# A change to a kernel

A Trainium2 kernel in raw Bass. Each change is traced through the code before it is run; then its result is given, and at the end why.

## The kernel

This version passes the check below. Parts that the changes do not touch are left out, as marked.

~~~python
from contextlib import ExitStack
import numpy as np
import concourse.bass as bass
from concourse import mybir
F32 = mybir.dt.float32
F32R = mybir.dt.float32r
I32 = mybir.dt.int32
U32 = mybir.dt.uint32
ALU = mybir.AluOpType
ACT = mybir.ActivationFunctionType
AX_X = mybir.AxisListType.X
P = 128
# ... lines 13 to 18 left out
def build(nc, x, adj, Wl, bl, Ws, bs, Wr, br, ln_w, ln_b,
          enc_w, enc_b, sw_w, sw_b, w1, b1, w2, b2, out):
    B, S, D = x.shape
    L = Wl.shape[0]
    C = D // P
    E, _, R = w1.shape
    TOKENS = B * S
    T = 2
    TILE = T * P
    TILES = TOKENS // TILE + E
    CAP = TOKENS + TILE
    TAIL = E * CAP
    WORDS = D + 4
    SCALE, SHIFT, PROB, ID = D, D + 1, D + 2, D + 3
    BATCH = 4
    RING = 8
# ... lines 35 to 39 left out
    with ctx:
        def sb(name, shape, dt=F32, where=ctx):
            return where.enter_context(nc.sbuf_tensor(name, shape, dt))
        def sem(name):
            return ctx.enter_context(nc.semaphore(name))
# ... lines 45 to 47 left out
        bank = [ctx.enter_context(nc.psum_tensor(f"bank{k}", [P, 512], F32)) for k in range(8)]
        ident = sb("ident", [P, P])
        ident_r = sb("ident_r", [P, P], F32R)
        w1_all = sb("w1_all", [P, E, C, R])
        w2_top = sb("w2_top", [P, E, D], F32R)
        w2_bottom = sb("w2_bottom", [P, E, D], F32R)
        b1_col = sb("b1_col", [P, E])
        tile_row = sb("tile_row", [1, TILES], I32)
        expert_words = sb("expert_words", [1, TILES // RING], I32)
        again = sb("again", [P, TILES, T], I32)
# ... lines 58 to 72 left out
        with gnn_ctx:
# ... lines 74 to 81 left out
            def ring_sb(n, name, shape, dt=F32):
                return [sb(f"{name}{k}", shape, dt, gnn_ctx) for k in range(n)]
# ... lines 84 to 108 left out
            rows = sb("rows", [P, RING, WORDS], F32, gnn_ctx)
# ... lines 110 to 126 left out
            earlier = sb("earlier", [P, P], F32, gnn_ctx)
# ... lines 128 to 199 left out
            PART = P // BATCH
# ... lines 201 to 278 left out
            with nc.Block() as block:
                @block.sync
                def _(sp):
# ... lines 282 to 293 left out
                    def step(i, key):
                        if known(i + 3, 0, key + 3):
                            load_x(i + 3, (key + 3) % 2)
                        if known(i + 1, 0, key + 1):
                            load_adj(i + 1, (key + 1) % ADJS)
                        if known(i - LAG, 1, key):
                            load_residual(i - LAG)
# ... lines 301 to 339 left out
                def _(pe):
                    def turn_h(v, n):
# ... lines 342 to 348 left out
                        rows = h0 if l == 0 else h1[key % 2]
                        for c in range(C):
                            last = pe.transpose(hT_bank[:, c * P:(c + 1) * P], rows[:, c * P:(c + 1) * P], ident[:])
                        last.then_inc(hT_done, 1)
                    def project(o, l, m, k):
                        for c in range(C):
# ... lines 355 to 357 left out
                            last = pe.matmul(o, lo, w_hi(l, m, c), start=False, stop=(c == C - 1), skip_group_check=True)
                        return last
                    def own_products(u, n, k):
# ... lines 361 to 364 left out
                        for c in range(C):
# ... lines 366 to 369 left out
                            last = pe.matmul(own_bank[:], lo, own_w_hi, start=False, stop=(c == C - 1), skip_group_check=True)
# ... lines 371 to 419 left out
                    def logits(s, k, n):
                        pe.wait_ge(route_made, 1)
                        pe.wait_ge(hThi_ready, n)
                        for c in range(C):
                            for t in range(BATCH):
                                last = pe.matmul(logit_rows_of[t * PART:(t + 1) * PART, :], route_w[:, c, :],
# ... lines 426 to 446 left out
                    def make_router():
                        pe.wait_ge(const_in, 16 * CONST_LOADS)
                        for c in range(C):
                            last = pe.transpose(setup_bank[0:R, c * P:(c + 1) * P], enc_in[:, c, :], ident[:])
# ... lines 451 to 457 left out
                    def turn_weights(l):
                        pe.wait_ge(wt_in[l], 16 * 3)
                        for m in range(3):
                            for dc in range(C):
# ... lines 462 to 464 left out
                                for oc in range(C):
                                    last = pe.transpose(weight_banks[n % 3][:, oc * P:(oc + 1) * P],
# ... lines 467 to 476 left out
                    def step(i, key):
                        for half, u, _, v, t in slots(i, key):
                            n = passed(i)
                            if u:
                                n, odd = number(u, half)
                                project_left(u, n, odd)
                                project_right(u, n, odd)
                            turning = half == 1 and sample(i, key, TURN_LAG)
                            routed = half == 0 and sample(i, key, LOGIT_LAG)
                            counted = half == 1 and batch_end(i, key, PLACE_LAG)
                            scored = half == 1 and batch_end(i, key, LOGIT_LAG)
                            if routed:
                                pe.wait_ge(x1T_copied, routed[0] + 1)
                                if routed[1] % BATCH == BATCH - 1:
                                    logits(*routed, n + 2 if t else UNITS)
                            if counted:
                                places(*counted, n, u)
                            if turning:
                                turn_x1_first(*turning, n)
                            if scored:
                                turn_logits(*scored, n)
                            if u:
                                turn_delta(n)
                            if turning:
                                turn_x1_last(*turning, n + 2 if t else UNITS)
                            if t:
                                turn_h(t, n + 2)
                            if v:
                                own_products(v, n + 1, 1 - odd)
                            if u:
                                aggregate(n, odd)
                            if u and isinstance(i, int) and i == 0:
                                make_router()
# ... lines 510 to 530 left out
                def _(act):
# ... lines 532 to 572 left out
                    def high_right(n):
                        act.wait_ge(right_done, n + 1)
                        act.copy(right_hi[:], right_bank[:, 0:D]).then_inc(righthi_ready, 1)
                    def high_deltaT(n):
# ... lines 577 to 579 left out
                        act.copy(turned_hi[:], turned_bank[:, TURNED]).then_inc(deltaThi_ready, 1)
                    def take_logits(s, k):
# ... lines 582 to 584 left out
                        act.copy(logit_rows[:], logit_rows_of).then_inc(rows_taken, BATCH)
# ... lines 586 to 600 left out
                    def copy_x1T(s, k, n):
# ... lines 602 to 606 left out
                        act.copy(x1T[:, k % BATCH, 0:2 * P], turned_bank[:, TURNED_X1]).then_inc(x1T_copied, 1)
# ... lines 608 to 613 left out
                    def split_w2(e, copy):
                        if copy == 0:
# ... lines 616 to 618 left out
                            act.copy(w2_spare_top[e % 2][R:P, :], w2_top[R:P, e, :].bitcast(F32)).then_inc(w2_spare_made, 1)
# ... lines 620 to 624 left out
                        else:
                            act.wait_ge(w2_spare_made, 2 * (e + 1))
                            act.copy(w2_bottom[0:LOW, e, :], w2_bottom[0:LOW, e, :].bitcast(F32)).then_inc(w2_high_made, 1)
                    def high_weights(l):
                        for m in range(3):
                            for dc in range(C):
                                n = (l * 3 + m) * C + dc
                                act.wait_ge(wT_done, n + 1)
                                act.copy(w_hi(l, m, dc), weight_banks[n % 3][:, 0:D]).then_inc(wT_hi_made, 1)
                    def step(i, key):
                        for half, u, _, v, t in slots(i, key):
                            n = passed(i)
                            finished = half == 1 and sample(i, key, LAG + 1)
                            turned_over = half == 0 and sample(i, key, LOGIT_LAG)
                            routed = half == 0 and batch_end(i, key, LOGIT_LAG)
                            compared = half == 0 and batch_end(i, key, CHOICE_LAG)
                            if u:
                                n, odd = number(u, half)
                                seed_left(u, n)
                                seed_right(u, n)
                            if turned_over:
                                copy_x1T(*turned_over, n)
                            if u:
                                exponentials(n, odd)
                                if half == (0 if isinstance(i, int) and i < LAG else 1) and known(i + 2, 0, key + 2):
                                    normalise_x(i + 2, key % 2)
                                self_term(n, odd)
                            if v:
                                seed_own(v, n + 1, 1 - odd)
                            if w2_turn(i, half):
                                split_w2(*w2_turn(i, half))
                            if u:
                                high_left(n)
                            if finished:
                                relu(finished[0])
                            if u:
                                high_right(n)
                                high_deltaT(n)
                            if t:
                                copy_hT(n + 2, odd, t[1], routed)
                            elif routed:
                                take_logits(*routed)
                            if compared:
                                route_odds(compared[0])
# ... lines 669 to 683 left out
                def _(dve):
# ... lines 685 to 701 left out
                    def masked_sums(u, n, odd):
# ... lines 703 to 710 left out
                        dve.tensor_tensor_reduce(delta[:], score_bank[:, EXPO], adj_in[key % ADJS][:], 1.0, 0.0,
                                                 ALU.mult, ALU.add, sum_all[odd][:]).then_inc(delta_ready, 1)
                        dve.wait_ge(delta_ready, n + 1)
                        dve.tensor_tensor_reduce(diagonal[:], delta[:], ident[:], 1.0, 0.0,
                                                 ALU.mult, ALU.add, sum_own[odd][:]).then_inc(own_ready, 1)
                    def denominator(n, odd):
# ... lines 717 to 719 left out
                        dve.tensor_scalar(denom[odd][:], exp_sum[odd][:], DENOM_EPS, sum_all[odd][:, 0:1],
                                          ALU.mult, ALU.add).then_inc(denom_done, 1)
# ... lines 722 to 729 left out
                    def centre(w, n, odd):
                        dve.wait_ge(stats_done, n + 1)
                        o = ctx_banks[odd][:, 0:D]
                        dve.scalar_tensor_tensor(o, o, mv[odd][:, 0:1], gamma[:, w[1], :],
                                                 ALU.subtract, ALU.mult).then_inc(centred, 1)
                    def scale_shift(w, n, odd):
# ... lines 736 to 746 left out
                        dve.scalar_tensor_tensor(o, ctx_banks[odd][:, 0:D], out_scale[odd][:, 0:1], beta[:, l, :],
                                                 ALU.mult, ALU.add).then_inc(tail_done, 1)
# ... lines 749 to 756 left out
                    def low_deltaT(n):
# ... lines 758 to 760 left out
                        dve.tensor_tensor(turned_lo[:], turned_bank[:, TURNED], turned_hi[:].bitcast(F32),
                                          ALU.subtract).then_inc(deltaTlo_ready, 1)
                    def residual(s, k):
                        dve.wait_ge(relu_done, s + 1)
                        dve.wait_ge(xres_loaded, 16 * (s + 1))
                        if not isinstance(s, int) or s >= RING:
                            dve.wait_ge(scattered[k], 16 // RING * (s - k))
                        dve.tensor_tensor(rows[:, k, 0:D], tail_out[:], x_res[:], ALU.add).then_inc(x1_ready, 1)
                    def low_weights(l):
                        for m in range(3):
                            for dc in range(C):
                                n = (l * 3 + m) * C + dc
                                dve.wait_ge(wT_hi_made, n + 1)
                                dve.tensor_tensor(w_lo(l, m, dc), weight_banks[n % 3][:, 0:D],
                                                  w_hi(l, m, dc).bitcast(F32), ALU.subtract).then_inc(wT_lo_made, 1)
                    def x1_stats(s, k):
# ... lines 777 to 779 left out
                        dve.bn_stats(x1_bn[:], rows[:, k, 0:D]).then_inc(x1_bn_done, 1)
# ... lines 781 to 785 left out
                    def read_logits(s, k):
                        first = k - (BATCH - 1)
# ... lines 788 to 798 left out
                    def compare_logits(s):
# ... lines 800 to 805 left out
                        dve.tensor_tensor(below[:], neg_logits[:], lowest[:].unsqueeze(2).broadcast_to([P, BATCH, E]),
                                          ALU.subtract).then_inc(below_ready, BATCH)
                    def weigh(s, k):
                        first = k - (BATCH - 1)
                        dve.wait_ge(odds_ready, s + 1)
                        dve.tensor_reduce(odds_sum[:], odds[:], AX_X, ALU.add).then_inc(odds_sum_done, BATCH)
# ... lines 812 to 818 left out
                        dve.reciprocal(rows[:, first:first + BATCH, PROB], odds_sum[:]).then_inc(prob_ready, BATCH)
# ... lines 820 to 834 left out
                    def number_rows(s, k):
                        first = k - (BATCH - 1)
# ... lines 837 to 839 left out
                        dve.tensor_copy(row_words[:, first:first + BATCH, ID], ids[:]).then_inc(ids_done, BATCH)
                        dve.wait_ge(ids_done, s + 1)
                        dve.tensor_scalar(ids[:], ids[:], float(BATCH * P), None, ALU.add).then_inc(ids_moved, BATCH)
                    def destinations(s, k):
                        first = k - (BATCH - 1)
# ... lines 845 to 848 left out
                        dve.tensor_reduce(dest[:], placed[:], AX_X, ALU.add).then_inc(dest_done, BATCH)
                        dve.wait_ge(dest_done, s + 1)
                        dve.tensor_copy(dest_words[:, first:first + BATCH], dest[:]).then_inc(dest_ready, BATCH)
# ... lines 852 to 861 left out
                    def tile_table():
# ... lines 863 to 865 left out
                        dve.tensor_tensor(o["held"], ends_of[0:TILES, :], o["bases"], ALU.subtract).then_inc(table, 1)
                        dve.tensor_copy(o["ends"][:, 0:E], ends_of[0:TILES, :]).then_inc(table, 1)
# ... lines 868 to 871 left out
                        dve.tensor_scalar(o["rounded"], o["rough"], ROUNDER, None, ALU.add).then_inc(table, 1)
                        dve.wait_ge(table, 4)
                        dve.tensor_scalar(o["tiles_of"], o["rounded"], ROUNDER, None, ALU.subtract).then_inc(table, 1)
# ... lines 875 to 879 left out
                        dve.tensor_reduce(o["tiles_upto"], o["lower_tiles"], AX_X, ALU.add).then_inc(table, 1)
# ... lines 881 to 884 left out
                        dve.tensor_reduce(o["expert"], o["behind"], AX_X, ALU.add).then_inc(table, 1)
# ... lines 886 to 893 left out
                        dve.scalar_tensor_tensor(o["in_expert"], o["skip"], -float(TILE), o["straight"],
                                                 ALU.mult, ALU.add).then_inc(table, 1)
                        dve.wait_ge(table, 11)
                        dve.tensor_reduce(o["end"], o["own_end"], AX_X, ALU.add).then_inc(table, 1)
                        dve.wait_ge(table, 12)
                        dve.scalar_tensor_tensor(o["in_buckets"], o["expert"], float(CAP), o["in_expert"],
                                                 ALU.mult, ALU.add).then_inc(table, 1)
# ... lines 901 to 904 left out
                        dve.tensor_tensor(o["twice"], o["in_buckets"], o["row"], ALU.subtract).then_inc(table, 1)
# ... lines 906 to 909 left out
                        dve.tensor_reduce(experts_by_word[:], placed_experts[:].rearrange("a (b k) -> a b k", k=RING),
                                          AX_X, ALU.add).then_inc(table, 1)
# ... lines 912 to 919 left out
                    def constants():
                        for k in range(2):
                            dve.memset(own_seed[:, :, SLOT[k]], 0.0).then_inc(seed_cleared, 1)
                        dve.memset(w2_bottom[R:P, :, :].bitcast(F32), 0.0).then_inc(w2_cleared, 1)
# ... lines 924 to 932 left out
                        dve.tensor_copy(ident_r[:], ident[:]).then_inc(ident_r_made, 1)
                    def centre_encoder():
                        turned_enc = setup_bank[0:R, 0:C * P]
                        dve.wait_ge(encT_done, 1)
                        dve.tensor_reduce(enc_sum[:], turned_enc, AX_X, ALU.add).then_inc(enc_summed, 1)
# ... lines 938 to 940 left out
                        dve.tensor_scalar(encT[:], turned_enc.rearrange("r (c p) -> r c p", c=C), enc_mean[:, 0:1], None,
                                          ALU.subtract).then_inc(encT_made, 1)
# ... lines 943 to 951 left out
                    def step(i, key):
                        for half, u, w, v, _ in slots(i, key):
# ... lines 954 to 960 left out
                            if half == 0 and isinstance(i, int) and i < LAG:
# ... lines 962 to 983 left out
                            if half == 0 and known(i + 2, 0, key + 2) and not (isinstance(i, int) and i < LAG):
# ... lines 985 to 1006 left out
                    assert C == 3
# ... lines 1008 to 1014 left out
                    def first_steps(i, key):
                        step(i, key)
                        if isinstance(i, int) and i == 0:
                            dve.wait_ge(filled, 1)
                            dve.wait_ge(const_in, 16 * CONST_LOADS)
                            dve.tensor_scalar(encb_wide[:], ones[0:R, :], encb_col[:, 0:1], None, ALU.mult
# ... lines 1021 to 1026 left out
                def _(pool):
                    def split_hT(n, odd, l):
                        pool.wait_ge(hThi_ready, n + 1)
                        if not isinstance(n, int) or n > 1:
                            pool.wait_ge(right_done, n - 1)
                        pool.tensor_tensor(own_lo[:, l, :, SLOT[odd]], hT[:].rearrange("p (c t) -> p c t", c=C),
                                           own_hi[:, l, :, SLOT[odd]].bitcast(F32), ALU.subtract).then_inc(hTlo_ready, 1)
                    def x1_scale(s, k):
# ... lines 1035 to 1038 left out
                        pool.tensor_scalar(x1_t[:], x1_mv[:, 1:2], LN_INPUT_EPS, None, ALU.add).then_inc(x1_eps_added, 1)
                        pool.wait_ge(x1_eps_added, s + 1)
                        pool.tensor_tensor(rows[:, k, SCALE:SCALE + 1], x1_t[:], minus_half[:, 0:1], ALU.pow
# ... lines 1042 to 1044 left out
                        pool.tensor_scalar(rows[:, k, SHIFT:SHIFT + 1], x1_mv[:, 0:1], rows[:, k, SCALE:SCALE + 1], -1.0,
                                           ALU.mult, ALU.mult).then_inc(x1_scale_ready, 1)
                    def count(s, k):
# ... lines 1048 to 1057 left out
                        pool.tensor_tensor(now[:, 1:5, :], one_hot[:], carry.unsqueeze(1).broadcast_to([P, BATCH, E]),
                                           ALU.add).then_inc(first_added, BATCH)
                        pool.wait_ge(first_added, s + 1)
                        pool.tensor_tensor(now[:, 2:5, :], now[:, 2:5, :], one_hot[:, 0:3, :], ALU.add
                                           ).then_inc(second_added, BATCH)
                        pool.wait_ge(second_added, s + 1)
                        pool.tensor_tensor(now[:, 3:5, :], now[:, 3:5, :], one_hot[:, 0:2, :], ALU.add
                                           ).then_inc(third_added, BATCH)
                        pool.wait_ge(third_added, s + 1)
                        pool.tensor_tensor(now[:, 4:5, :], now[:, 4:5, :], one_hot[:, 0:1, :], ALU.add
                                           ).then_inc(counts_ready, BATCH)
                    def scatter(s, slot):
                        pool.wait_ge(dest_ready, s + 1)
                        pool.nop(nofuse=True)
                        pool.indirect_dma_start(
                            buckets, bass.IndirectOffsetOnAxis(ap=dest_words[:, slot:slot + 1].bitcast(U32), axis=0),
                            rows[:, slot, :], None
# ... lines 1075 to 1091 left out
                    def square_denominator(n, odd):
                        pool.wait_ge(denom_done, n + 1)
                        if not isinstance(n, int) or n > 1:
# ... lines 1095 to 1098 left out
                    def layer_scale(n, odd):
                        pool.wait_ge(stats_done, n + 1)
                        pool.wait_ge(denomsq_done, n + 1)
                        pool.tensor_tensor(var_e[odd][:], mv[odd][:, 1:2], denom_sq[odd][:], ALU.add
                                           ).then_inc(eps_added, 1)
                        pool.wait_ge(eps_added, n + 1)
                        if not isinstance(n, int) or n > 1:
# ... lines 1106 to 1108 left out
                    def x_scale(s):
# ... lines 1110 to 1113 left out
                        pool.tensor_scalar(ln1_t[:], ln1_mv[:, 1:2], LN_INPUT_EPS, None, ALU.add
# ... lines 1115 to 1122 left out
                    def step(i, key):
                        for half, u, w, _, t in slots(i, key):
                            if half == 0 and isinstance(i, int) and i < LAG:
                                x_scale(i + 2)
                            if w:
                                layer_scale(*number(w, 1 - half))
                            if u:
                                n, odd = number(u, half)
                                square_denominator(n, odd)
                            measured = half == 1 and sample(i, key, TURN_LAG)
                            chosen = half == 0 and batch_end(i, key, PLACE_LAG)
                            if chosen:
                                count(*chosen)
                            for s, k, slot in leaving(i, key, half):
                                scatter(s, slot)
                            if u:
                                cut_high(n)
                                cut_low(n)
                            if half == 0 and known(i + 2, 0, key + 2) and not (isinstance(i, int) and i < LAG):
                                x_scale(i + 2)
                            if measured:
                                x1_scale(*measured)
                            if t:
                                split_hT(n + 2, odd, t[1])
                    pool.memset(minus_half[:], -0.5)
                    pool.memset(ident[:], 0.0).then_inc(zeroed, 1)
                    pool.wait_ge(zeroed, 1)
                    pool.nop(nofuse=True)
                    pool.affine_select(out=ident[:], in_=ident[:], compare_op=ALU.not_equal, fill=1.0,
# ... lines 1152 to 1167 left out
                    pool.iota(ids[:], pattern=[[P, BATCH]], base=0, channel_multiplier=1,
                              allow_small_or_imprecise_dtypes=True).then_inc(ids_made, 1)
                    pool.wait_ge(pads_cleared, 1)
                    pool.iota(pads[:].bitcast(I32)[:, :, ID], pattern=[[1, T]], base=TOKENS, channel_multiplier=T
                              ).then_inc(pads_made, 1)
                    for name, pattern, base, by_partition in (
                            ("bases", [[CAP, E]], FRONT, 0), ("experts", [[1, E + 1]], 0, 0), ("number", [[1, 1]], 0, 1),
                            ("straight", [[1, 1]], FRONT, TILE), ("lower", [[1, E], [-1, E]], 0, 0), ("position", [[1, T]], 0, T)):
                        pool.iota(per_tile[name][:], pattern=pattern, base=base, channel_multiplier=by_partition,
                                  allow_small_or_imprecise_dtypes=True).then_inc(row_consts, 1)
                    pool.wait_ge(row_consts, 6)
                    pool.nop(nofuse=True)
                    pool.tensor_scalar(per_tile["lower"][:], per_tile["lower"][:], 0.0, None, ALU.is_ge
                                       ).then_inc(route_consts_made, 1)
                    steps(pool, step)
        ffn_ctx = ExitStack()
# ... lines 1184 to 1234 stand in the diff
                        sp.wait_ge(scattered[k], 16 * (B // RING))
# ... lines 1236 to 1376 stand in the diff
                    for k in range(GELUS):
                        for row in (HIGH, LOW):
                            dve.memset(gelu_bottom[k][row:row + 1, :].bitcast(F32), 1.0).then_inc(ones_set, 1)
# ... lines 1380 to 1395 stand in the diff
                            pool.nop(nofuse=True)
# ... lines 1397 to 1409 stand in the diff
_INS = ["x", "adj", "L0_gnn_Wl", "L0_gnn_bl", "L0_gnn_Ws", "L0_gnn_bs", "L0_gnn_Wr", "L0_gnn_br",
        "L0_gnn_ln_w", "L0_gnn_ln_b", "L0_ffn_enc_w", "L0_ffn_enc_b", "L0_ffn_sw_w", "L0_ffn_sw_b",
        "L0_ffn_w1", "L0_ffn_b1", "L0_ffn_w2", "L0_ffn_b2"]
_OUTS = [((128, 128, 384), "float32")]
def kernel(**inputs):
    import numpy as _np
    import concourse.bacc as _bacc
    from concourse import mybir as _mybir
    from concourse.bass_utils import run_bass_kernel_spmd as _run
    nc = _bacc.Bacc("TRN2", target_bir_lowering=False, num_devices=1)
    arrays, args = {}, []
    for name in _INS:
        a = _np.ascontiguousarray(inputs[name])
        arrays[f"in_{name}_dram"] = a
        args.append(nc.dram_tensor(f"in_{name}_dram", a.shape, _mybir.dt.from_np(a.dtype), kind="ExternalInput").ap())
    for i, (shape, dtype) in enumerate(_OUTS):
# ... lines 1426 to 1431 left out
~~~

## The check

Each version is built for the chip and then run in the instruction-level simulator with its race detector on. The run must end, and the outputs must be finite and agree with the reference within bounds. A version can fail by a data race, a semaphore race, a deadlock, NaN or inf, wrong values, a read of memory that it has not written, or a refusal by the build. The simulator fills memory that was never written with NaN and refuses most reads of bytes that still belong to an earlier tile.

## Change 1, to the kernel above

~~~diff
--- before.py
+++ after.py
@@ -1184,51 +1184,52 @@
         with ffn_ctx:
             def ring_sb(n, name, shape, dt=F32):
                 return [sb(f"{name}{k}", shape, dt, ffn_ctx) for k in range(n)]
-            OUT_RING = 4
-            tok = ring_sb(RING, "tok", [P, T, WORDS])
-            n2_rows = ring_sb(2, "n2_rows", [P, T, D])
+            OUT_RING, HELD = 4, 12
+            assert TILES % HELD == 0
+            tok = ring_sb(HELD, "tok", [P, T, WORDS])
+            n2_rows = ring_sb(3, "n2_rows", [P, T, D])
             n2T = ring_sb(2, "n2T", [P, C, TILE])
-            w1_pick = ring_sb(2, "w1_pick", [P, C, 2, R])
-            b1_pick = ring_sb(2, "b1_pick", [P, 1])
+            w1_pick = ring_sb(3, "w1_pick", [P, C, 2, R])
+            b1_pick = ring_sb(3, "b1_pick", [P, 1])
             gelu_out = ring_sb(2, "gelu_out", [P, TILE])
             gelu_top = ring_sb(4, "gelu_top", [P, TILE], F32R)
             gelu_bottom = ring_sb(4, "gelu_bottom", [P, TILE], F32R)
             out_rows = ring_sb(OUT_RING, "out_rows", [P, T, D])
-            row_ids = ring_sb(RING, "row_ids", [P, T], I32)
-            tok_loaded = [sem(f"tok_loaded{k}") for k in range(RING)]
+            row_ids = ring_sb(HELD, "row_ids", [P, T], I32)
+            tok_loaded = [sem(f"tok_loaded{k}") for k in range(HELD)]
             stored = [sem(f"stored{k}") for k in range(OUT_RING)]
             ids_kept = sem("ids_kept")
             ones_set = sem("ones_set")
-            n2_act_ready, n2_dve_ready, turned, first_copied, last_copied = map(sem, (
-                "n2_act_ready", "n2_dve_ready", "turned", "first_copied", "last_copied"))
-            w1_picked, b1_picked, hidden_done, gelu_ready, gelu_top_ready, gelu_bottom_ready = map(sem, (
-                "w1_picked", "b1_picked", "hidden_done", "gelu_ready", "gelu_top_ready", "gelu_bottom_ready"))
-            y_done, y_ready = sem("y_done"), sem("y_ready")
-            turn_banks = ((bank[0], bank[1]), (bank[2], bank[3]))
-            hidden_banks = (bank[4], bank[5])
-            y_banks = (bank[6], bank[7])
-            OUTPUT, GELUS, DEPTH = 4, 4, 5
+            n2_act_ready, n2_dve_ready, first_copied, last_copied = map(sem, (
+                "n2_act_ready", "n2_dve_ready", "first_copied", "last_copied"))
+            w1_picked, b1_picked, gelu_ready, gelu_top_ready, gelu_bottom_ready = map(sem, (
+                "w1_picked", "b1_picked", "gelu_ready", "gelu_top_ready", "gelu_bottom_ready"))
+            products_done, y_ready = sem("products_done"), sem("y_ready")
+            first_banks, last_bank = (bank[0], bank[1]), bank[2]
+            hidden_banks = (bank[3][:, 0:TILE], bank[4][:, 0:TILE])
+            y_banks = (bank[5], bank[6], bank[7])
+            PICK, TURN, COPY, HIDDEN, GELU, SPLIT, OUTPUT, DEPTH = 1, 1, 2, 3, 4, 5, 6, 7
+            GELUS = 4
             def tiles(eng, step):
                 for i in range(TILES + DEPTH):
-                    step(i, i % RING)
+                    step(i)
             def read_words(eng):
                 return [eng.value_load(expert_words[0:1, b:b + 1], min_val=0, max_val=(1 << BITS * RING) - 1)
                         for b in range(TILES // RING)]
             def expert_in(words, j):
                 return (words[j // RING] >> (BITS * (j % RING))) & (E - 1)
             def there(j):
-                return not isinstance(j, int) or 0 <= j < TILES
-            def past(j, n):
-                return not isinstance(j, int) or j >= n
+                return 0 <= j < TILES
             with nc.Block() as block:
                 @block.sync
                 def _(sp):
-                    def load(j, k):
+                    def load(j):
+                        k = j % HELD
                         row = sp.value_load(tile_row[0:1, j:j + 1], min_val=0, max_val=TAIL)
-                        if past(j, RING):
-                            sp.wait_ge(y_ready, T * (j - RING) + T)
+                        if j >= HELD:
+                            sp.wait_ge(y_ready, T * (j - HELD) + T)
                             sp.nop(nofuse=True)
-                            sp.wait_ge(ids_kept, j - RING + 1)
+                            sp.wait_ge(ids_kept, j - HELD + 1)
                         sp.dma_start(tok[k][:], buckets[bass.ds(row, TILE), :].rearrange("(p t) w -> p t w", t=T)
                                      ).then_inc(tok_loaded[k], 16)
                     for k in range(RING):
@@ -1236,141 +1237,147 @@
                     sp.wait_ge(pads_stored, 16 * (E + 1))
                     sp.wait_ge(tiles_ready, 1)
                     for j in range(TILES):
-                        load(j, j % RING)
+                        load(j)
                     for k in range(OUT_RING):
                         sp.wait_ge(stored[k], 16 * T * (TILES // OUT_RING))
                 @block.tensor
                 def _(pe):
-                    def turn(j, k):
+                    def turn(j):
                         pe.wait_ge(n2_act_ready, j + 1)
                         pe.wait_ge(n2_dve_ready, j + 1)
-                        if past(j, 2):
+                        if j >= 2:
                             pe.wait_ge(first_copied, j - 1)
-                            pe.wait_ge(last_copied, j - 1)
-                        first, last_bank = turn_banks[k % 2]
                         for c in range(C):
-                            o = first[:, c * TILE:(c + 1) * TILE] if c < 2 else last_bank[:, 0:TILE]
+                            if c == 2 and j >= 1:
+                                pe.wait_ge(last_copied, j)
+                            o = first_banks[j % 2][:, c * TILE:(c + 1) * TILE] if c < 2 else last_bank[:, 0:TILE]
                             for t in range(T):
                                 last = pe.transpose(o[:, t * P:(t + 1) * P],
-                                                    n2_rows[k % 2][:, t, c * P:(c + 1) * P], ident[:])
-                        last.then_inc(turned, 1)
-                    def hidden(j, k):
+                                                    n2_rows[j % 3][:, t, c * P:(c + 1) * P], ident[:])
+                        return last
+                    def hidden(j):
                         pe.wait_ge(w1_picked, j + 1)
                         pe.wait_ge(first_copied, j + 1)
                         pe.wait_ge(last_copied, j + 1)
-                        if past(j, 2):
+                        if j >= 2:
                             pe.wait_ge(gelu_ready, j - 1)
-                        o = hidden_banks[k % 2][:, 0:TILE]
                         for c in range(C):
-                            last = pe.matmul(o, w1_pick[k % 2][:, c, :, :].rearrange("p h r -> p (h r)"),
-                                             n2T[k % 2][:, c, :], start=(c == 0), stop=(c == C - 1))
-                        last.then_inc(hidden_done, 1)
-                    def output(j, k):
+                            last = pe.matmul(hidden_banks[j % 2], w1_pick[j % 3][:, c, :, :].rearrange("p h r -> p (h r)"),
+                                             n2T[j % 2][:, c, :], start=(c == 0), stop=(c == C - 1))
+                        return last
+                    def output(j):
                         e = expert_in(words, j)
                         pe.wait_ge(gelu_top_ready, j + 1)
                         pe.wait_ge(gelu_bottom_ready, j + 1)
                         for t in range(T):
-                            if past(j, 1):
-                                pe.wait_ge(y_ready, T * (j - 1) + t + 1)
-                            o, rows = y_banks[t][:, 0:D], slice(t * P, (t + 1) * P)
-                            pe.matmul(o, gelu_top[k % GELUS][:, rows], w2_top[:, e, :], start=True, stop=False)
-                            pe.matmul(o, gelu_bottom[k % GELUS][:, rows], w2_bottom[:, e, :], start=False, stop=True
-                                      ).then_inc(y_done, 1)
-                    def step(i, k):
-                        if there(i - 1):
-                            turn(i - 1, k - 1)
-                        if there(i - 2):
-                            hidden(i - 2, k - 2)
+                            n = T * j + t
+                            if n >= 3:
+                                pe.wait_ge(y_ready, n - 2)
+                            o, rows = y_banks[n % 3][:, 0:D], slice(t * P, (t + 1) * P)
+                            pe.matmul(o, gelu_top[j % GELUS][:, rows], w2_top[:, e, :], start=True, stop=False)
+                            last = pe.matmul(o, gelu_bottom[j % GELUS][:, rows], w2_bottom[:, e, :], start=False, stop=True)
+                        return last
+                    def step(i):
+                        if there(i - HIDDEN):
+                            last = hidden(i - HIDDEN)
+                        if there(i - TURN):
+                            last = turn(i - TURN)
                         if there(i - OUTPUT):
-                            output(i - OUTPUT, (k - OUTPUT) % RING)
+                            last = output(i - OUTPUT)
+                        if TURN <= i < TILES + OUTPUT:
+                            last.then_inc(products_done, 1)
                     pe.wait_ge(tiles_ready, 2)
                     words = read_words(pe)
                     pe.wait_ge(ones_set, 3 * GELUS)
                     tiles(pe, step)
                 @block.scalar
                 def _(act):
-                    def normalise(j, k):
-                        act.wait_ge(tok_loaded[k], 16 // RING * (j - k) + 16)
-                        if past(j, 2):
-                            act.wait_ge(turned, j - 1)
-                        act.activation(n2_rows[k % 2][:, 0, :], tok[k][:, 0, 0:D], ACT.Identity,
+                    def normalise(j):
+                        k = j % HELD
+                        act.wait_ge(tok_loaded[k], 16 * (j // HELD) + 16)
+                        if j >= 3:
+                            act.wait_ge(products_done, j - 3 + TURN)
+                        act.activation(n2_rows[j % 3][:, 0, :], tok[k][:, 0, 0:D], ACT.Identity,
                                        bias=tok[k][:, 0, SHIFT:SHIFT + 1], scale=tok[k][:, 0, SCALE:SCALE + 1]
                                        ).then_inc(n2_act_ready, 1)
-                    def pick_w1(j, k):
+                    def pick_w1(j):
                         e = expert_in(words, j)
-                        if past(j, 2):
-                            act.wait_ge(hidden_done, j - 1)
-                        act.copy(w1_pick[k % 2][:], w1_all[:, e, :, :].unsqueeze(2).broadcast_to([P, C, 2, R])
+                        if j >= 3:
+                            act.wait_ge(products_done, j - 3 + HIDDEN)
+                        act.copy(w1_pick[j % 3][:], w1_all[:, e, :, :].unsqueeze(2).broadcast_to([P, C, 2, R])
                                  ).then_inc(w1_picked, 1)
-                        if past(j, 2):
-                            act.wait_ge(gelu_ready, j - 1)
-                        act.copy(b1_pick[k % 2][:], b1_col[:, bass.ds(e, 1)]).then_inc(b1_picked, 1)
-                    def copy_first(j, k):
-                        act.wait_ge(turned, j + 1)
-                        if past(j, 2):
-                            act.wait_ge(hidden_done, j - 1)
-                        act.copy(n2T[k % 2][:, 0:2, :].rearrange("p c t -> p (c t)"), turn_banks[k % 2][0][:, 0:2 * TILE]
+                        if j >= 3:
+                            act.wait_ge(gelu_ready, j - 2)
+                        act.copy(b1_pick[j % 3][:], b1_col[:, bass.ds(e, 1)]).then_inc(b1_picked, 1)
+                    def copy_first(j):
+                        act.wait_ge(products_done, j + TURN)
+                        if j >= 2:
+                            act.wait_ge(products_done, j - 2 + HIDDEN)
+                        act.copy(n2T[j % 2][:, 0:2, :].rearrange("p c t -> p (c t)"), first_banks[j % 2][:, 0:2 * TILE]
                                  ).then_inc(first_copied, 1)
-                    def gelu(j, k):
-                        act.wait_ge(hidden_done, j + 1)
+                    def gelu(j):
+                        act.wait_ge(products_done, j + HIDDEN)
                         act.wait_ge(b1_picked, j + 1)
-                        if past(j, 2):
+                        if j >= 2:
                             act.wait_ge(gelu_top_ready, j - 1)
                             act.wait_ge(gelu_bottom_ready, j - 1)
-                        act.activation(gelu_out[k % 2][:], hidden_banks[k % 2][:, 0:TILE], ACT.Gelu,
-                                       bias=b1_pick[k % 2][:, 0:1]).then_inc(gelu_ready, 1)
-                    def step(i, k):
+                        act.activation(gelu_out[j % 2][:], hidden_banks[j % 2], ACT.Gelu,
+                                       bias=b1_pick[j % 3][:, 0:1]).then_inc(gelu_ready, 1)
+                    def step(i):
+                        if there(i - COPY):
+                            copy_first(i - COPY)
+                        if there(i - GELU):
+                            gelu(i - GELU)
                         if there(i):
-                            normalise(i, k)
-                        if there(i - 1):
-                            pick_w1(i - 1, k - 1)
-                            copy_first(i - 1, k - 1)
-                        if there(i - 2):
-                            gelu(i - 2, k - 2)
+                            normalise(i)
+                        if there(i - PICK):
+                            pick_w1(i - PICK)
                     act.wait_ge(tiles_ready, 2)
                     words = read_words(act)
                     tiles(act, step)
                 @block.vector
                 def _(dve):
-                    def normalise(j, k):
-                        dve.wait_ge(tok_loaded[k], 16 // RING * (j - k) + 16)
-                        if past(j, 2):
-                            dve.wait_ge(turned, j - 1)
-                        dve.tensor_scalar(n2_rows[k % 2][:, 1, :], tok[k][:, 1, 0:D], tok[k][:, 1, SCALE:SCALE + 1],
+                    def normalise(j):
+                        k = j % HELD
+                        dve.wait_ge(tok_loaded[k], 16 * (j // HELD) + 16)
+                        if j >= 3:
+                            dve.wait_ge(products_done, j - 3 + TURN)
+                        dve.tensor_scalar(n2_rows[j % 3][:, 1, :], tok[k][:, 1, 0:D], tok[k][:, 1, SCALE:SCALE + 1],
                                           tok[k][:, 1, SHIFT:SHIFT + 1], ALU.mult, ALU.add).then_inc(n2_dve_ready, 1)
-                    def copy_last(j, k):
-                        dve.wait_ge(turned, j + 1)
-                        if past(j, 2):
-                            dve.wait_ge(hidden_done, j - 1)
-                        dve.tensor_copy(n2T[k % 2][:, 2, :], turn_banks[k % 2][1][:, 0:TILE]).then_inc(last_copied, 1)
-                    def gelu_high(j, k):
+                    def copy_last(j):
+                        dve.wait_ge(products_done, j + TURN)
+                        if j >= 2:
+                            dve.wait_ge(products_done, j - 2 + HIDDEN)
+                        dve.tensor_copy(n2T[j % 2][:, 2, :], last_bank[:, 0:TILE]).then_inc(last_copied, 1)
+                    def gelu_high(j):
                         dve.wait_ge(gelu_ready, j + 1)
-                        if past(j, GELUS):
-                            dve.wait_ge(y_done, T * (j - GELUS) + T)
-                        dve.tensor_copy(gelu_top[k % GELUS][:], gelu_out[k % 2][:]).then_inc(gelu_top_ready, 1)
-                    def gelu_low(j, k):
+                        if j >= GELUS:
+                            dve.wait_ge(products_done, j - GELUS + OUTPUT)
+                        dve.tensor_copy(gelu_top[j % GELUS][:], gelu_out[j % 2][:]).then_inc(gelu_top_ready, 1)
+                    def gelu_low(j):
                         dve.wait_ge(gelu_top_ready, j + 1)
-                        dve.tensor_tensor(gelu_bottom[k % GELUS][0:R, :], gelu_out[k % 2][0:R, :],
-                                          gelu_top[k % GELUS][0:R, :].bitcast(F32), ALU.subtract
+                        dve.tensor_tensor(gelu_bottom[j % GELUS][0:R, :], gelu_out[j % 2][0:R, :],
+                                          gelu_top[j % GELUS][0:R, :].bitcast(F32), ALU.subtract
                                           ).then_inc(gelu_bottom_ready, 1)
-                    def combine(j, k):
+                    def combine(j):
+                        k, n = j % HELD, j % OUT_RING
+                        dve.wait_ge(products_done, j + OUTPUT)
                         for t in range(T):
-                            dve.wait_ge(y_done, T * j + t + 1)
-                            if past(j, OUT_RING) and t == 0:
-                                dve.wait_ge(stored[k % OUT_RING], 16 * T // OUT_RING * (j - OUT_RING - k % OUT_RING) + 16 * T)
-                            dve.scalar_tensor_tensor(out_rows[k % OUT_RING][:, t, :], y_banks[t][:, 0:D],
+                            if j >= OUT_RING and t == 0:
+                                dve.wait_ge(stored[n], 16 * T * (j // OUT_RING))
+                            dve.scalar_tensor_tensor(out_rows[n][:, t, :], y_banks[(T * j + t) % 3][:, 0:D],
                                                      tok[k][:, t, PROB:PROB + 1], tok[k][:, t, 0:D],
                                                      ALU.mult, ALU.add).then_inc(y_ready, 1)
-                    def step(i, k):
+                    def step(i):
+                        if there(i - COPY):
+                            copy_last(i - COPY)
                         if there(i - DEPTH):
-                            combine(i - DEPTH, (k - DEPTH) % RING)
+                            combine(i - DEPTH)
                         if there(i):
-                            normalise(i, k)
-                        if there(i - 1):
-                            copy_last(i - 1, k - 1)
-                        if there(i - 2):
-                            gelu_high(i - 2, k - 2)
-                            gelu_low(i - 2, k - 2)
+                            normalise(i)
+                        if there(i - SPLIT):
+                            gelu_high(i - SPLIT)
+                            gelu_low(i - SPLIT)
                     for k in range(GELUS):
                         dve.memset(gelu_bottom[k][HIGH:P, :].bitcast(F32), 0.0).then_inc(ones_set, 1)
                     dve.wait_ge(ones_set, GELUS)
@@ -1380,16 +1387,16 @@
                     tiles(dve, step)
                 @block.gpsimd
                 def _(pool):
-                    def keep_ids(j, k):
-                        pool.wait_ge(tok_loaded[k], 16 // RING * (j - k) + 16)
-                        if past(j, RING):
-                            pool.wait_ge(stored[k % OUT_RING], 16 * T // OUT_RING * (j - RING - k % OUT_RING) + 16 * T)
+                    def keep_ids(j):
+                        k = j % HELD
+                        pool.wait_ge(tok_loaded[k], 16 * (j // HELD) + 16)
+                        if j >= HELD:
+                            pool.wait_ge(stored[j % OUT_RING], 16 * T * ((j - HELD) // OUT_RING + 1))
                         pool.nop(nofuse=True)
-                        pool.tensor_tensor(row_ids[k][:], tok[k][:, :, ID].bitcast(I32),
-                                           again[:, j, :] if isinstance(j, int) else
-                                           again[:, bass.ds(j, 1), :].rearrange("p a t -> p (a t)"), ALU.add
+                        pool.tensor_tensor(row_ids[k][:], tok[k][:, :, ID].bitcast(I32), again[:, j, :], ALU.add
                                            ).then_inc(ids_kept, 1)
-                    def store(j, k):
+                    def store(j):
+                        k, n = j % HELD, j % OUT_RING
                         pool.wait_ge(ids_kept, j + 1)
                         for t in range(T):
                             pool.wait_ge(y_ready, T * j + t + 1)
@@ -1397,13 +1404,13 @@
                             pool.indirect_dma_start(
                                 out.rearrange("b s d -> (b s) d"),
                                 bass.IndirectOffsetOnAxis(ap=row_ids[k][:, t:t + 1].bitcast(U32), axis=0),
-                                out_rows[k % OUT_RING][:, t, :], None, bounds_check=last_token, oob_is_err=False
-                            ).then_inc(stored[k % OUT_RING], 16)
-                    def step(i, k):
-                        if there(i - 2):
-                            keep_ids(i - 2, (k - 2) % RING)
+                                out_rows[n][:, t, :], None, bounds_check=last_token, oob_is_err=False
+                            ).then_inc(stored[n], 16)
+                    def step(i):
+                        if there(i - SPLIT):
+                            keep_ids(i - SPLIT)
                         if there(i - DEPTH):
-                            store(i - DEPTH, (k - DEPTH) % RING)
+                            store(i - DEPTH)
                     pool.wait_ge(tiles_ready, 2 + T)
                     last_token = pool.snap(TOKENS - 1)
                     tiles(pool, step)
~~~

### Trace

1. The diff, hunk by hunk.
   - Setup: `tok`, `row_ids` and `tok_loaded` go from 8 to `HELD` = 12. `n2_rows`, `w1_pick` and `b1_pick` go from 2 to 3.
   - Semaphores: `turned`, `hidden_done` and `y_done` are replaced by `products_done`.
   - Banks: `first_banks` 0, 1; `last_bank` 2; hidden 3, 4; y 5, 6, 7.
   - Lags: PICK 1, TURN 1, COPY 2, HIDDEN 3, GELU 4, SPLIT 5, OUTPUT 6, DEPTH 7.
   - sync: `load(j)` with slot `j % HELD`.
   - tensor: new order hidden, turn, output, with one increment per step.
   - scalar and vector: new step orders and `products_done` thresholds.
   - gpsimd: `keep_ids` at lag 5 and `store` at lag 7.

2. Sizes. Does `assert TILES % HELD == 0` hold? TOKENS is 128·128 = 16384 from `_OUTS`, and TILE is 256, so TILES = 64 + E. The mask `& (E - 1)` and `TILES // RING` words suit E = 8: 72 tiles, 9 words, and 72 = 12·6. E itself sits in left-out lines; 8 is the value those lines fit. The added space is about 12.4 KB for `tok`, 3 KB for `n2_rows` and 1.5 KB for `w1_pick`. The printed FFN and lasting buffers come to roughly 112 KB with R = 64, far under the 208 KiB the Trainium skill gives as usable. The semaphores grow by a net two: four more `tok_loaded`, three removed, one added.

3. What does `products_done` count? `if TURN <= i < TILES + OUTPUT: last.then_inc(products_done, 1)` adds one at i = 1..77, so the value after step i is i. turn(j) runs at i = j+1, hidden(j) at j+3 and output(j) at j+6. The thresholds `j + TURN`, `j + HIDDEN` and `j + OUTPUT` name exactly those steps.
   Is `last` fresh at every counted step? i = 1 and 2: turn. i = 3..5: turn follows hidden. i = 6..77: output is last. So it is always the newest product of that step. The Trainium skill's TensorE page says matmuls start and complete in program order, so the last one's increment covers the earlier ones in the step. Only TensorE increments it.

4. PSUM banks. turn(j) writes bank j%2 after `pe.wait_ge(first_copied, j - 1)`, which means copy_first(j-2) has finished, the previous reader of that bank. Bank 2 is single: for c == 2, `pe.wait_ge(last_copied, j)` means copy_last(j-1) has finished. `2 * TILE` = 512 floats is exactly one bank.
   hidden(j) writes bank 3 + j%2 after `gelu_ready` ≥ j-1, so gelu(j-2) has read it. For y, n = 2j+t uses bank 5 + n%3. `pe.wait_ge(y_ready, n - 2)` means combine item n-3 has finished, the previous user. At j = 2, t = 0: n = 4, the wait is 2, and item 1 was in the same bank 6. combine indexes `(T * j + t) % 3`, the same bank. No bank has a reader and a writer together.

5. SBUF rings of the tensor inputs.
   - normalise(j) on both engines waits `j - 3 + TURN`, so turn(j-3), the previous reader of `n2_rows[j % 3]`, is done.
   - copy_first and copy_last wait for `j - 2 + HIDDEN` = j+1. That is hidden(j-2), at step j+1, the same step as turn(j), whose threshold is also j+1. `n2T[j % 2]` is free.
   - pick_w1(j) waits `j - 3 + HIDDEN` = j: hidden(j-3). `b1_pick` waits `gelu_ready` ≥ j-2: gelu(j-3).
   
   Is hidden's read ordered after its inputs? `w1_picked`, `first_copied` and `last_copied` are each awaited at j+1.

6. The gelu chain. gelu(j) overwrites `gelu_out[j % 2]` after top and bottom reach j-1, so both readers of j-2 are done. gelu_high(j) waits `j - GELUS + OUTPUT` = j+2, which is output(j-4), the last reader of the four-deep pair. gelu_low writes the bottom later on the same engine behind `gelu_top_ready` ≥ j+1, so it inherits that wait. The constant rows are filled once per slot by the `ones_set` lines, and gelu_low writes only `[0:R]`. output(j) waits for both ready counts. No unwritten operand is met.

7. Could the steps lock one another? Take a middle step i = 20.
   - TensorE: hidden(17) needs ACT step 19 and DVE step 19. turn(19) needs both normalise(19) at step 19 and copy_last(18), the first act of DVE step 20. output(14) needs gelu_low(14) from DVE step 19 and `y_ready` ≥ 27 at t = 1 (n = 29), which is combine(13) t = 0, in DVE step 20.
   - DVE step 20: copy_last(18) needs products 19. combine(13) needs 19. normalise(20) needs 18. gelu_high(15) needs gelu(15), ACT step 19, and products 17.
   - ACT step 20: copy_first(18) and gelu(16) need 19; gelu(16) also needs gelu_low(14), DVE step 19. normalise(20) needs 18. pick_w1(19) needs 19 and gelu(16), issued just before it.
   
   TensorE step 20 thus leans on DVE step 20, which leans only on step 19 of the others. There is no cycle. First trips: ACT and DVE step 0 need only loads, then turn(0) gives products 1. Last: combine(71) at i = 78 waits 77, and TensorE reaches 77 at i = 77.

8. The token ring. load(12) rewrites `tok[0]` after `y_ready` ≥ 2 and `ids_kept` ≥ 1: combine(0) and keep_ids(0). Is ACT's read in normalise(0) covered? combine(0) waited for products 6, which follows turn(0), which waited for `n2_act_ready`. Yes. `tok_loaded[k]` is awaited at `16 * (j // HELD) + 16`: 16 for j = 0, 32 for j = 12. The second load starts only after the first has been awaited, so two DMAs never share the count.
   Progress: normalise(12) needs load(12), which needs combine(0) at DVE step 7 and keep_ids(0) at pool step 5. Both precede step 12.

9. Stores. The Trainium skill's DMA page warns that two DMAs in flight on one semaphore can fill each other's count. store(j) issues two per slot, and every wait uses whole multiples of 32, so both must land. Could store(4) add to `stored[0]` before store(0) lands? combine(4) first waits `16 * T * (4 // 4)` = 32, and store(4) waits for combine(4)'s `y_ready`. It cannot. keep_ids(12) waits `16 * T * (0 // 4 + 1)` = 32, store(0), the last reader of `row_ids[0]`. keep_ids(17) on `stored[1]` waits 32·(5//4 + 1) = 64, store(5), correct. That runs at pool step 22, after store(14) was issued, so it does not wait on its own future.
   The final wait is 32·18 = 576 per semaphore, and 18 stores of two DMAs each give 576.

10. Moved names. No remaining printed FFN line uses `past`, `turn_banks`, `turned`, `hidden_done` or `y_done`. `again[:, j, :]` is [P, 2], matching `row_ids[k]`. GpSimd touches only SBUF there, and `y_banks` is read by VectorE with a single PSUM input. Whether a left-out line uses one of the new constant names cannot be told; nothing printed does.

11. Weighing. No fault was found. The riskiest access is turn(j) into the single `last_bank`, closed by `pe.wait_ge(last_copied, j)`; the next is the shared count, closed by one increment at each of steps 1..77. What remains is the left-out value of E and the total of semaphores. The forecast is a pass.

Verdict before the run: it passes the check (chance of passing: 91 in 100).

### Result

The version passed the check. It also gave the right result on a Trainium2 chip.

## Why change 1 passed

A near version failed with a data race:

~~~text
PsumBankConflict: PSUM bank conflict (core 0): DVE READ(bank1) and the earlier PE WRITE(bank1) both use PSUM bank 1, partitions 0-31, and nothing orders them: the earlier instruction is PE instruction #10419 and engine DVE is only synchronized with PE instructions through #10413.
Prior Instruction I-47928 :  PE Matmult out=[dt.float32@bank1_set+384:[[512, 128], [1, 128]]] in=[dt.float32@ident_set:[[128, 128], [1, 128]], dt.float32@n2_rows1_set+640:[[768, 128], [1, 128]]] start_tensor_calc=True stop_tensor_calc=True is_transpose=True tile_size=(128, 128) tile_position=(0, 0)  update:S[products_done]++1
[cut]
~~~

From that version to this one (the hunks that bear on the fault; 5 others are left out):

~~~diff
--- before.py
+++ after.py
@@ -1206,8 +1206,8 @@
                 "w1_picked", "b1_picked", "gelu_ready", "gelu_top_ready", "gelu_bottom_ready"))
             products_done, y_ready = sem("products_done"), sem("y_ready")
-            turn_banks = ((bank[0][:, 0:2 * TILE], bank[1][:, 0:TILE]), (bank[2][:, 0:2 * TILE], bank[1][:, TILE:2 * TILE]))
-            hidden_banks = (bank[3][:, 0:TILE], bank[3][:, TILE:2 * TILE])
-            y_banks = ((bank[4], bank[5]), (bank[6], bank[7]))
-            TURN, COPY, HIDDEN, GELU, SPLIT, OUTPUT, DEPTH = 1, 2, 3, 4, 5, 6, 7
+            first_banks, last_bank = (bank[0], bank[1]), bank[2]
+            hidden_banks = (bank[3][:, 0:TILE], bank[4][:, 0:TILE])
+            y_banks = (bank[5], bank[6], bank[7])
+            PICK, TURN, COPY, HIDDEN, GELU, SPLIT, OUTPUT, DEPTH = 1, 1, 2, 3, 4, 5, 6, 7
             GELUS = 4
             def tiles(eng, step):
@@ -1248,8 +1248,8 @@
                         if j >= 2:
                             pe.wait_ge(first_copied, j - 1)
-                            pe.wait_ge(last_copied, j - 1)
-                        first, last_bank = turn_banks[j % 2]
                         for c in range(C):
-                            o = first[:, c * TILE:(c + 1) * TILE] if c < 2 else last_bank
+                            if c == 2 and j >= 1:
+                                pe.wait_ge(last_copied, j)
+                            o = first_banks[j % 2][:, c * TILE:(c + 1) * TILE] if c < 2 else last_bank[:, 0:TILE]
                             for t in range(T):
                                 last = pe.transpose(o[:, t * P:(t + 1) * P],
@@ -1347,5 +1349,5 @@
                         if j >= 2:
                             dve.wait_ge(products_done, j - 2 + HIDDEN)
-                        dve.tensor_copy(n2T[j % 2][:, 2, :], turn_banks[j % 2][1]).then_inc(last_copied, 1)
+                        dve.tensor_copy(n2T[j % 2][:, 2, :], last_bank[:, 0:TILE]).then_inc(last_copied, 1)
                     def gelu_high(j):
                         dve.wait_ge(gelu_ready, j + 1)
~~~

The riskiest place is the third transpose target. All tiles now share `last_bank` = `bank[2]`, so turn(j) would overwrite or collide with VectorE's copy_last(j-1). The line that keeps it right is `pe.wait_ge(last_copied, j)`, placed before the c == 2 transposes.

The near version split one bank between the parities: `bank[1][:, 0:TILE]` and `bank[1][:, TILE:2 * TILE]`. It waited only for `pe.wait_ge(last_copied, j - 1)`, the tile two back. The message's write fits turn(1): `n2_rows1_set+640` is t = 1, c = 2 (384 + 256), and `bank1_set+384` is TILE + P. The reader is likely copy_last(0), which waits for turn(0) only. Instruction #10413 to #10419 is six transposes, C·T of one turn. The columns are disjoint, yet the bank is the same.

The rule, from the message and the Trainium skill's PSUM page, is that two engines must be ordered per bank (and quadrant), not per address. The page gives error 1004 and mostly wrong reads for such a pair on chip; the near version's chip behaviour is not run.

`hidden_banks` had the same split in `bank[3]`, with gelu as reader. That was a further likely conflict, not run; banks 3 and 4 remove it.

The trace in hindsight. The forecast was right. Step 4 decided it: bank 2 waits for copy_last(j-1), hidden alternates banks 3 and 4, and y item n waits for item n-3. Step 7 adds that the tight wait closes no cycle. No step that bears on the verdict is false; one remark in step 2 is, that E sits in left-out lines: the printed `E, _, R = w1.shape` takes it from the shape of an input.

Recounted: `products_done` reaches 77, combine(71) waits 77, `stored` ends at 32·18 = 576, and `tok` grows by 4·3104 = 12416 bytes.

Step 2 rested on values that are not printed but come with the inputs, E = 8 and R = 64. The result settles that the assert, the space and the semaphore total hold for the real values, and it closes step 10's doubt about left-out uses of names. It does not show E or R themselves.

To carry over. When a change repacks PSUM tiles or shares a bank between successive tiles, check that every TensorE write into that bank (and quadrant) is ordered with the other engine's reads of any columns in it, the write behind the read or the read behind the write, not just with those of the same columns.
